# A change to a kernel

A Trainium2 kernel in Tile for eight cores. Each change is traced through the code before it is run; then its result is given, and at the end why.

## The inputs

From the reference program:

~~~python
kernel_name = 'mk_prb_d1_jaxref_r2_11a9bf'
_drawn_inputs = setup_float32
def setup_float32(seed: int=0):
    np.random.seed(seed)
    _w = jnp.asarray
    def _L0_attn_setup():
        import jax, jax.numpy as jnp
        import numpy as np
        B, S, E = (2, 1024, 512)
        H, W_SIZE = (16, 128)
        D = E // H
        key = jax.random.key(0)
        ks = jax.random.split(key, 7)
        std = 1.0 / np.sqrt(E)
        return {'x': jax.random.normal(ks[0], (B, S, E), dtype=jnp.float32), 'Wq': jax.random.normal(ks[1], (E, E), dtype=jnp.float32) * std, 'bq': jax.random.normal(ks[2], (E,), dtype=jnp.float32) * std, 'Wk': jax.random.normal(ks[3], (E, E), dtype=jnp.float32) * std, 'bk': jax.random.normal(ks[4], (E,), dtype=jnp.float32) * std, 'Wv': jax.random.normal(ks[5], (E, E), dtype=jnp.float32) * std, 'bv': jax.random.normal(ks[6], (E,), dtype=jnp.float32) * std}
    _L0_attn_in = _L0_attn_setup()
    def _L0_ffn_setup():
        import math
        import jax, jax.numpy as jnp
        import numpy as np
        CAPACITY_FACTOR = 1.25
        key = jax.random.key(0)
        ks = jax.random.split(key, 5)
        B, S, H, F, E = (4, 2048, 512, 512, 32)
        scale_in = 1.0 / math.sqrt(H)
        scale_mid = 1.0 / math.sqrt(F)
        return {'x': jax.random.normal(ks[0], (B, S, H), dtype=jnp.float32), 'w_router': jax.random.normal(ks[1], (H, E), dtype=jnp.float32) * scale_in, 'w_gate': jax.random.normal(ks[2], (E, H, F), dtype=jnp.float32) * scale_in, 'w_up': jax.random.normal(ks[3], (E, H, F), dtype=jnp.float32) * scale_in, 'w_down': jax.random.normal(ks[4], (E, F, H), dtype=jnp.float32) * scale_mid}
    _L0_ffn_in = _L0_ffn_setup()
    _d = {'L0_attn_x': _L0_attn_in['x'], 'L0_attn_Wq': _L0_attn_in['Wq'], 'L0_attn_bq': _L0_attn_in['bq'], 'L0_attn_Wk': _L0_attn_in['Wk'], 'L0_attn_bk': _L0_attn_in['bk'], 'L0_attn_Wv': _L0_attn_in['Wv'], 'L0_attn_bv': _L0_attn_in['bv'], 'L0_ffn_w_router': _L0_ffn_in['w_router'], 'L0_ffn_w_gate': _L0_ffn_in['w_gate'], 'L0_ffn_w_up': _L0_ffn_in['w_up'], 'L0_ffn_w_down': _L0_ffn_in['w_down']}
    _x0 = _d['L0_attn_x']
    _d['L0_attn_x'] = jax.random.normal(jax.random.fold_in(jax.random.key(0), 1), (8, 1024, 512), dtype=_x0.dtype)
    del _x0
    return _d
def setup_float32(seed=0):
    import zlib
    import numpy as np
    out = dict(_drawn_inputs(seed))
    spreads = {}
    factors = {'L0_attn_Wq': 2.833, 'L0_attn_bq': 8.0, 'L0_attn_bk': 8.0, 'L0_attn_bv': 8.0}
    for name, (base, spread) in spreads.items():
        noise = np.random.default_rng([zlib.crc32(name.encode()), seed]).standard_normal(out[name].shape)
        drawn = base * np.exp(spread * noise) if base else spread * noise
        out[name] = jnp.asarray(drawn.astype(out[name].dtype))
    for name, factor in factors.items():
        out[name] = (out[name] * factor).astype(out[name].dtype)
    return out
def setup_inputs():
    return {k: jnp.asarray(v).astype(jnp.bfloat16) for k, v in setup_float32(0).items()}
~~~

## The kernel

This version passes the check below. Lines that stand in the diff are not repeated here, as marked.

~~~python
from contextlib import ExitStack
import concourse.bass as bass
import concourse.tile as tile
from concourse import mybir
from concourse.kernels.custom_comms.operand import get_peer_info
from concourse.libnrt import ArmIdentity
from concourse.masks import make_identity
BF = mybir.dt.bfloat16
F32 = mybir.dt.float32
I32 = mybir.dt.int32
U32 = mybir.dt.uint32
ALU = mybir.AluOpType
ACTF = mybir.ActivationFunctionType
AX = mybir.AxisListType
P = 128
NB = 8
E = 512
H = 16
D = 32
NE = 32
EL = 4
C = 320
CR = 321
G8 = [list(range(8))]
SCALE = float(D) ** -0.5
CORES = {}
for _k in range(128):
    _a = ArmIdentity(_k, n=128)
    CORES[_a.logical] = _a.pa
def input_shard_spec():
    shard = ("core_a", "core_b", "hbm")
    return {
        "L0_ffn_w_gate": (shard, None, None),
        "L0_ffn_w_up": (shard, None, None),
        "L0_ffn_w_down": (shard, None, None),
    }
def kernel(tc, ins, outs):
    nc = tc.nc
    x = ins["L0_attn_x"]
    out = outs[0]
    xflat = x[:, :, :].rearrange("b s e -> (b s) e")
    oflat = out[:, :, :].rearrange("b s e -> (b s) e")
    pid_sp = nc.sync.partition_id()
    pid_v = nc.vector.partition_id()
    ctx = ExitStack()
    with ctx:
        const = ctx.enter_context(tc.tile_pool(name="const", bufs=1))
        big = ctx.enter_context(tc.tile_pool(name="big", bufs=1))
        work = ctx.enter_context(tc.tile_pool(name="work", bufs=2))
        ppool = ctx.enter_context(tc.tile_pool(name="pp", bufs=4))
        spsum = ctx.enter_context(tc.tile_pool(name="sps", bufs=2, space=bass.MemoryType.PSUM))
# ... lines 52 to 68 stand in the diff
        arena = big.tile([P, 34816], BF, name="arena")
# ... lines 70 to 76 stand in the diff
        c_ref = arena[:, 21760:23040].rearrange("p (g c) -> p g c", c=64)
        eqh = arena[:, 23040:24320].rearrange("p (g c) -> p g c", c=64)
        pl = arena[:, 29696:32256].rearrange("p (k g c) -> p k g c", k=2, c=64)
        def load_experts(els):
            for el in els:
                for k, n in enumerate(("w_gate", "w_up", "w_down")):
                    nc.sync.dma_start(out=wexp[:, el, k], in_=ins["L0_ffn_" + n][el, :, :].rearrange("(t p) f -> p t f", p=P))
        load_experts((0, 1))
        ident = const.tile([P, P], BF, name="ident")
        make_identity(nc, ident[:])
        ones = const.tile([P, P], BF, name="ones")
        nc.vector.memset(ones[:], 1.0)
        warm = const.tile([P, 1], F32, name="warm")
        nc.vector.memset(warm[:], 0.0)
# ... lines 91 to 145 stand in the diff
        wc = const.tile([P, 4, NE], F32, name="wc")
        csb = const.tile([P, NE], F32, name="csb")
        nc.vector.tensor_scalar(out=csb[:], in0=csum[:], scalar1=-1.0 / E, scalar2=None, op0=ALU.mult)
        nc.vector.tensor_tensor(out=wc[:], in0=wr[:], in1=csb[:].unsqueeze(1).to_broadcast([P, 4, NE]), op=ALU.add)
        whi = const.tile([P, 4, NE], BF, name="whi")
        nc.vector.tensor_copy(whi[:], wc[:])
        wlo = const.tile([P, 4, NE], BF, name="wlo")
        nc.vector.tensor_tensor(out=wlo[:], in0=wc[:], in1=whi[:], op=ALU.subtract)
        xT = ppool.tile([P, 4, NB * P], BF, name="xT", tag="pt")
        logit = big.tile([P, NB, NE], F32, name="logit")
        mx = big.tile([P, NB], F32, name="mx")
# ... lines 157 to 185 stand in the diff
        for b in range(NB):
            nc.tensor.matmul(cn[:], lhsT=ones[:, 0:NB], rhs=oneh[:, b, :], start=(b == 0), stop=(b == NB - 1))
        pay = big.tile([NB, P + NE], F32, name="pay")
        nc.vector.tensor_copy(pay[:, 0:P], ct[:])
        nc.vector.tensor_copy(pay[:, P:P + NE], cn[:])
        rec = big.tile([NB, 8, P + NE], F32, name="rec")
        with tc.collective(replica_groups=G8, shared_outs=[rec[:]], sems=1, stream="r") as cc:
# ... lines 193 to 237 stand in the diff
        slb = big.tile([P, 64], F32, name="slb")
        nc.vector.tensor_scalar(out=slb[:], in0=cps[:], scalar1=-512.0, scalar2=slot0[:, 0:1], op0=ALU.mult, op1=ALU.add)
        totm = big.tile([64, 64, EL], BF, name="totm")
        nc.vector.tensor_tensor(out=totm[:], in0=tri[0:64, 0:64].unsqueeze(2).to_broadcast([64, 64, EL]),
                                in1=tot[:].unsqueeze(1).to_broadcast([64, 64, EL]), op=ALU.mult)
# ... lines 243 to 248 stand in the diff
        nc.vector.tensor_reduce(out=red[:], in_=posm[:], axis=AX.X, op=ALU.add)
        sli = big.tile([P, 64], I32, name="sli")
        nc.vector.tensor_tensor(out=sli[:], in0=red[:], in1=slb[:], op=ALU.add)
        loi = big.tile([P, 64], I32, name="loi")
        nc.vector.tensor_scalar(out=loi[:], in0=sli[:], scalar1=63, scalar2=None, op0=ALU.bitwise_and)
        hii = big.tile([P, 64], I32, name="hii")
        nc.vector.tensor_scalar(out=hii[:], in0=sli[:], scalar1=6, scalar2=None, op0=ALU.logical_shift_right)
        lof = big.tile([P, 64], BF, name="lof")
        nc.vector.tensor_copy(lof[:], loi[:])
        hif = big.tile([P, 64], BF, name="hif")
        nc.vector.tensor_copy(hif[:], hii[:])
        nc.vector.tensor_tensor(out=eqh, in0=hif[:].unsqueeze(1).to_broadcast([P, 20, 64]),
# ... lines 261 to 345 stand in the diff
                    nc.tensor.matmul(vs[:], lhsT=selcol[:, jb, :], rhs=v1[:, jb, hh * 8:(hh + 1) * 8, :],
                                     start=(jb == 0), stop=(jb == NB - 1))
# ... lines 348 to 369 stand in the diff
                if jb < NB - 1:
                    nc.gpsimd.affine_select(out=pt[:, hs, 2 * P:3 * P], in_=pt[:, hs, 2 * P:3 * P], pattern=[[0, 8], [-1, P]],
                                            compare_op=ALU.is_ge, fill=1.0, base=0, channel_multiplier=1)
        def pv(ib):
            for hh in range(2):
                po = mm_tile([P, 8, D + 1])
                nc.tensor.matmul(po[:], lhsT=far[:, ib, :], rhs=stk[:, hh, :], start=True, stop=False, skip_group_check=True)
                for hl in range(8):
                    h = hh * 8 + hl
                    for kb in range(max(ib - 1, 0), min(ib + 2, NB)):
                        cc0 = (ib - kb + 1) * P
                        nc.tensor.matmul(po[:, hl, :], lhsT=pts[kb][:, h, cc0:cc0 + P], rhs=v1[:, kb, h, :],
                                         start=False, stop=(hl == 7 and kb == min(ib + 1, NB - 1)), skip_group_check=True)
                ri = work.tile([P, 8, 1], F32, name="ri")
                nc.vector.reciprocal(ri[:], po[:, :, D:D + 1])
                at = work.tile([P, 8, D], F32, name="at")
# ... lines 386 to 415 stand in the diff
                pg = mm_tile([P, C])
                for kt in range(4):
                    nc.tensor.matmul(pg[:], lhsT=wexp[:, el, 0, kt, ft * P:(ft + 1) * P], rhs=xgT[:, kt, el * C:(el + 1) * C],
                                     start=(kt == 0), stop=(kt == 3))
                pu = mm_tile([P, C])
                for kt in range(4):
                    nc.tensor.matmul(pu[:], lhsT=wexp[:, el, 1, kt, ft * P:(ft + 1) * P], rhs=xgT[:, kt, el * C:(el + 1) * C],
                                     start=(kt == 0), stop=(kt == 3))
                th = work.tile([P, C], BF, name="th")
                nc.scalar.activation(out=th[:], in_=pg[:], func=ACTF.Tanh, scale=0.5)
# ... lines 426 to 469 stand in the diff
~~~

## The check

Each version is built for the chip and then run in the instruction-level simulator with its race detector on. The run must end, and the outputs must be finite and agree with the reference within bounds. A version can fail by a data race, a semaphore race, a deadlock, NaN or inf, wrong values, a read of memory that it has not written, or a refusal by the build. The simulator fills memory that was never written with NaN and refuses most reads of bytes that still belong to an earlier tile. Tile gives a tile its slot at its first write; tiles of one tag take their slots in the order in which the code first writes them, while other ready work may be reordered; a deadlock over slots is found when the kernel is built.

## Change 1, to the kernel above

~~~diff
--- before.py
+++ after.py
@@ -52,17 +52,19 @@
         mpsum = ctx.enter_context(tc.tile_pool(name="mps", bufs=4, space=bass.MemoryType.PSUM))
         def mm_tile(shape, dt=F32):
             return mpsum.tile(shape, dt, name="mm", tag="mm")
+        man = ctx.enter_context(tc.manual_schedule(engines={mybir.EngineType.PE, mybir.EngineType.Activation,
+                                                            mybir.EngineType.DVE, mybir.EngineType.Pool}))
+        wr = const.tile([P, 4, NE], BF, name="wr")
+        nc.scalar.dma_start(out=wr[:], in_=ins["L0_ffn_w_router"][:, :].rearrange("(t p) e -> p t e", p=P))
         xs = big.tile([P, NB, E], BF, name="xs")
         for i in range(4):
             nc.sync.dma_start(
                 out=xs[:, 2 * i:2 * i + 2, :],
                 in_=x[bass.ds(pid_sp, 1), i * 256:(i + 1) * 256, :].rearrange("o (n p) e -> p (o n) e", p=P),
             )
-        wr = const.tile([P, 4, NE], BF, name="wr")
-        nc.scalar.dma_start(out=wr[:], in_=ins["L0_ffn_w_router"][:, :].rearrange("(t p) e -> p t e", p=P))
         wall = ppool.tile([P, 3, 4, E], BF, name="wall", tag="pt")
         for m, n in enumerate(("Wq", "Wk", "Wv")):
-            nc.scalar.dma_start(out=wall[:, m], in_=ins["L0_attn_" + n][:, :].rearrange("(t p) k -> p t k", p=P))
+            nc.sync.dma_start(out=wall[:, m], in_=ins["L0_attn_" + n][:, :].rearrange("(t p) k -> p t k", p=P))
         braw = const.tile([16, 3, D], BF, name="braw")
         for m, n in enumerate(("bq", "bk", "bv")):
             nc.sync.dma_start(out=braw[:, m, :], in_=ins["L0_attn_" + n][:].rearrange("(c d) -> c d", d=D))
@@ -70,7 +72,7 @@
         wexp = arena[:, 0:24576].rearrange("p (e m t f) -> p e m t f", e=EL, m=3, t=4)
         xg = arena[:, 24576:29696].rearrange("p (g f) -> p g f", g=10)
         xgT = arena[:, 29696:34816].rearrange("p (t s) -> p t s", t=4)
-        recv = arena[:, 0:32768].rearrange("p (b r f) -> p b r f", b=NB, r=8)
+        recv = arena[:, 18432:34816].rearrange("p (b r f) -> p b r f", b=4, r=8)
         lo_ref = arena[:, 12288:16384].rearrange("p (l c) -> p l c", c=64)
         oh = arena[:, 16384:20480].rearrange("p (l c) -> p l c", c=64)
         hi_ref = arena[:, 20480:21760].rearrange("p (a b c) -> p a b c", b=5, c=64)
@@ -91,55 +93,28 @@
         nc.scalar.activation(out=warm[:], in_=warm[:], func=ACTF.Exp)
         desc32 = const.tile([P, NE], F32, name="desc32")
         nc.gpsimd.iota(desc32[:], pattern=[[-1, NE]], base=NE, channel_multiplier=0, allow_small_or_imprecise_dtypes=True)
+        i8 = const.tile([P, 8], F32, name="i8")
+        nc.gpsimd.iota(i8[:], pattern=[[1, 8]], base=0, channel_multiplier=0, allow_small_or_imprecise_dtypes=True)
+        mhalf = const.tile([P, NB], F32, name="mhalf")
+        nc.gpsimd.memset(mhalf[:], -0.5)
+        tri = const.tile([P, P], BF, name="tri")
+        nc.gpsimd.affine_select(out=tri[:], in_=ones[:], pattern=[[1, P]], compare_op=ALU.is_gt, fill=0.0,
+                                base=0, channel_multiplier=-1)
+        iotap = const.tile([P, 1], F32, name="iotap")
+        nc.gpsimd.iota(iotap[:], pattern=[[0, 1]], base=0, channel_multiplier=1, allow_small_or_imprecise_dtypes=True)
+        nc.gpsimd.iota(lo_ref, pattern=[[1, 64], [0, 64]], base=0, channel_multiplier=0, allow_small_or_imprecise_dtypes=True)
+        nc.gpsimd.iota(hi_ref, pattern=[[8, 4], [1, 5], [0, 64]], base=0, channel_multiplier=0, allow_small_or_imprecise_dtypes=True)
         descb = const.tile([P, NE], BF, name="descb")
         nc.vector.tensor_copy(descb[:], desc32[:])
         identf = const.tile([P, P], F32, name="identf")
         nc.vector.tensor_copy(identf[:], ident[:])
-        tri = const.tile([P, P], BF, name="tri")
-        nc.gpsimd.affine_select(out=tri[:], in_=ones[:], pattern=[[1, P]], compare_op=ALU.is_gt, fill=0.0,
-                                base=0, channel_multiplier=-1)
-        onesf = const.tile([P, P], F32, name="onesf")
-        nc.gpsimd.memset(onesf[:], 1.0)
-        mhalf = const.tile([P, NB], F32, name="mhalf")
-        nc.gpsimd.memset(mhalf[:], -0.5)
         myc = const.tile([P, EL], F32, name="myc")
         nc.vector.tensor_copy(myc[:], desc32[:, bass.ds(pid_v * EL, EL)])
         slot0 = const.tile([P, 1], F32, name="slot0")
         nc.vector.tensor_scalar(out=slot0[:], in0=myc[:, 0:1], scalar1=512.0, scalar2=None, op0=ALU.mult)
-        nc.gpsimd.iota(lo_ref, pattern=[[1, 64], [0, 64]], base=0, channel_multiplier=0, allow_small_or_imprecise_dtypes=True)
-        nc.gpsimd.iota(hi_ref, pattern=[[8, 4], [1, 5], [0, 64]], base=0, channel_multiplier=0, allow_small_or_imprecise_dtypes=True)
-        nc.gpsimd.iota(c_ref, pattern=[[0, 20], [1, 64]], base=0, channel_multiplier=0, allow_small_or_imprecise_dtypes=True)
-        iotap = const.tile([P, 1], F32, name="iotap")
-        nc.gpsimd.iota(iotap[:], pattern=[[0, 1]], base=0, channel_multiplier=1, allow_small_or_imprecise_dtypes=True)
-        i8 = const.tile([P, 8], F32, name="i8")
-        nc.gpsimd.iota(i8[:], pattern=[[1, 8]], base=0, channel_multiplier=0, allow_small_or_imprecise_dtypes=True)
         before = const.tile([P, 8], F32, name="before")
         nc.vector.tensor_copy(before[:, 0:1], i8[:, bass.ds(pid_v, 1)])
         nc.vector.tensor_scalar(out=before[:], in0=i8[:], scalar1=before[:, 0:1], scalar2=None, op0=ALU.is_lt)
-        selcol = const.tile([P, NB, 40], BF, name="selcol")
-        nc.gpsimd.memset(selcol[:], 0.0)
-        for jb in range(NB):
-            nc.gpsimd.memset(selcol[:, jb, jb:jb + 1], 1.0)
-            nc.gpsimd.memset(selcol[:, jb, 32 + jb:33 + jb], 1.0)
-        far8 = const.tile([40, 4, NB], F32, name="far8")
-        nc.gpsimd.memset(far8[:], 0.0)
-        for r0 in (0, 32):
-            nc.gpsimd.iota(far8[r0:r0 + 8, 0, :], pattern=[[1, NB]], base=0, channel_multiplier=-1, allow_small_or_imprecise_dtypes=True)
-            fr = far8[r0:r0 + 8]
-            nc.vector.tensor_tensor(out=fr[:, 1], in0=fr[:, 0], in1=fr[:, 0], op=ALU.mult)
-            nc.vector.tensor_scalar(out=fr[:, 2], in0=fr[:, 1], scalar1=1.5, scalar2=None, op0=ALU.is_ge)
-        far = const.tile([40, NB, P], BF, name="far")
-        nc.vector.tensor_copy(far[:], far8[:, 2, :].unsqueeze(2).to_broadcast([40, NB, P]))
-        def rstd(dst, var, n):
-            nc.gpsimd.tensor_scalar(out=dst, in0=var, scalar1=1e-5, scalar2=None, op0=ALU.add)
-            nc.gpsimd.tensor_tensor(out=dst, in0=dst, in1=mhalf[:, 0:n], op=ALU.pow)
-        evac_n = [0]
-        def evac(dst, src):
-            evac_n[0] += 1
-            if evac_n[0] % 2:
-                nc.vector.tensor_copy(dst, src)
-            else:
-                nc.scalar.copy(dst, src)
         csum = mm_tile([P, NE])
         for kt in range(4):
             nc.tensor.matmul(csum[:], lhsT=ones[:], rhs=wr[:, kt, :], start=(kt == 0), stop=(kt == 3))
@@ -157,29 +132,72 @@
         m2 = big.tile([P, NB], F32, name="m2")
         t0 = big.tile([P, NB, NE], BF, name="t0")
         oneh = big.tile([P, NB, NE], BF, name="oneh")
-        for hf in range(2):
-            lg = mm_tile([P, 4, NE])
-            for b in range(4):
-                blk = 4 * hf + b
-                pt = mm_tile([P, 4, P], BF)
-                for kt in range(4):
-                    nc.tensor.transpose(pt[:, kt, :], xs[:, blk, kt * P:(kt + 1) * P], ident[:])
-                xv = xT[:, :, blk * P:(blk + 1) * P]
-                if b % 2:
-                    nc.vector.tensor_copy(xv, pt[:])
-                else:
-                    nc.scalar.copy(xv, pt[:])
-                for kt in range(4):
-                    for w in (whi, wlo):
-                        nc.tensor.matmul(lg[:, b, :], lhsT=xT[:, kt, blk * P:(blk + 1) * P], rhs=w[:, kt, :],
-                                         start=(kt == 0 and w is whi), stop=(kt == 3 and w is wlo))
+        xn = big.tile([P, NB, E], BF, name="xn", tag="xn")
+        xnT = big.tile([P, 4, NB * P], BF, name="xnT")
+        st = big.tile([P, NB, 6], F32, name="st")
+        mv = big.tile([P, NB, 2], F32, name="mv")
+        rs = big.tile([P, NB], F32, name="rs")
+        lgs = {}
+        def raw_transposes(blk):
+            pt = mm_tile([P, 4, P], BF)
+            for kt in range(4):
+                nc.tensor.transpose(pt[:, kt, :], xs[:, blk, kt * P:(kt + 1) * P], ident[:])
+            nc.scalar.copy(xT[:, :, blk * P:(blk + 1) * P], pt[:])
+        def route(blk):
+            hf, b = divmod(blk, 4)
+            if b == 0:
+                lgs[hf] = spsum.tile([P, 4, NE], F32, name="lg", tag="sp")
+            for kt in range(4):
+                for w in (whi, wlo):
+                    nc.tensor.matmul(lgs[hf][:, b, :], lhsT=xT[:, kt, blk * P:(blk + 1) * P], rhs=w[:, kt, :],
+                                     start=(kt == 0 and w is whi), stop=(kt == 3 and w is wlo))
+        def choose(hf):
+            lg = lgs[hf]
             hs = slice(4 * hf, 4 * hf + 4)
             nc.vector.tensor_reduce(out=mx[:, hs], in_=lg[:], axis=AX.X, op=ALU.max)
             nc.vector.tensor_tensor(out=t0[:, hs], in0=lg[:], in1=mx[:, hs].unsqueeze(2).to_broadcast([P, 4, NE]), op=ALU.is_equal)
-            nc.scalar.copy(logit[:, hs], lg[:])
             nc.vector.tensor_tensor(out=t0[:, hs], in0=t0[:, hs], in1=descb[:].unsqueeze(1).to_broadcast([P, 4, NE]), op=ALU.mult)
             nc.vector.tensor_reduce(out=m2[:, hs], in_=t0[:, hs], axis=AX.X, op=ALU.max)
             nc.vector.tensor_tensor(out=oneh[:, hs], in0=t0[:, hs], in1=m2[:, hs].unsqueeze(2).to_broadcast([P, 4, NE]), op=ALU.is_equal)
+            nc.scalar.copy(logit[:, hs], lg[:])
+        def stats(b):
+            nc.vector.bn_stats(st[:, b, :], xs[:, b, :])
+            nc.vector.bn_aggr(mv[:, b, :], st[:, b, :])
+        def rstd(dst, var, n):
+            nc.gpsimd.tensor_scalar(out=dst, in0=var, scalar1=1e-5, scalar2=None, op0=ALU.add)
+            nc.gpsimd.tensor_tensor(out=dst, in0=dst, in1=mhalf[:, 0:n], op=ALU.pow)
+        def normalise(b):
+            nc.vector.tensor_scalar(out=xn[:, b, :], in0=xs[:, b, :], scalar1=mv[:, b, 0:1], scalar2=rs[:, b:b + 1],
+                                    op0=ALU.subtract, op1=ALU.mult)
+        def xn_transposes(b):
+            pt = mm_tile([P, 4, P], BF)
+            for kt in range(4):
+                nc.tensor.transpose(pt[:, kt, :], xn[:, b, kt * P:(kt + 1) * P], ident[:])
+            nc.scalar.copy(xnT[:, :, b * P:(b + 1) * P], pt[:])
+        wT = ppool.tile([P, 3, 4, E], BF, name="wT", tag="pt")
+        def w_transposes(m, kt):
+            pt = mm_tile([P, 4, P], BF)
+            for et in range(4):
+                nc.tensor.transpose(pt[:, et, :], wall[:, m, et, kt * P:(kt + 1) * P], ident[:])
+            nc.scalar.copy(wT[:, m, kt, :], pt[:].rearrange("p a b -> p (a b)"))
+        raw_transposes(0)
+        raw_transposes(1)
+        for i in range(1, 4):
+            raw_transposes(2 * i)
+            route(2 * i - 2)
+            raw_transposes(2 * i + 1)
+            route(2 * i - 1)
+        stats(0)
+        stats(1)
+        stats(2)
+        stats(3)
+        choose(0)
+        rstd(rs[:, 0:4], mv[:, 0:4, 1], 4)
+        stats(4)
+        stats(5)
+        route(6)
+        route(7)
+        choose(1)
         ct = mm_tile([NB, P])
         nc.tensor.transpose(ct[:], m2[:], identf[:])
         cn = mm_tile([NB, NE])
@@ -193,45 +211,23 @@
             (rs0,) = cc.sems
             cc.remote_dma_broadcast_einops(rec[:], pay[:], remote_sem=rs0, repeat="R p f -> S p R f")
             cc.wait_inc(rs0, 16, acquire=[rec[:]])
-        xn = big.tile([P, NB, E], BF, name="xn", tag="xn")
-        xnT = big.tile([P, 4, NB * P], BF, name="xnT")
-        st = big.tile([P, NB, 6], F32, name="st")
-        mv = big.tile([P, NB, 2], F32, name="mv")
-        rs = big.tile([P, NB], F32, name="rs")
-        for i in range(4):
-            for b in (2 * i, 2 * i + 1):
-                nc.vector.bn_stats(st[:, b, :], xs[:, b, :])
-                nc.vector.bn_aggr(mv[:, b, :], st[:, b, :])
-            rstd(rs[:, 2 * i:2 * i + 2], mv[:, 2 * i:2 * i + 2, 1], 2)
-            for b in (2 * i, 2 * i + 1):
-                nc.vector.tensor_scalar(out=xn[:, b, :], in0=xs[:, b, :], scalar1=mv[:, b, 0:1], scalar2=rs[:, b:b + 1],
-                                        op0=ALU.subtract, op1=ALU.mult)
-                pt = mm_tile([P, 4, P], BF)
-                for kt in range(4):
-                    nc.tensor.transpose(pt[:, kt, :], xn[:, b, kt * P:(kt + 1) * P], ident[:])
-                nc.scalar.copy(xnT[:, :, b * P:(b + 1) * P], pt[:])
-        for b in range(NB):
-            nc.gpsimd.tensor_tensor(out=xs[:, b, :], in0=xs[:, b, :], in1=xn[:, b, :], op=ALU.add)
-        wT = ppool.tile([P, 3, 4, E], BF, name="wT", tag="pt")
-        for m in range(3):
-            for kt in range(4):
-                pt = mm_tile([P, 4, P], BF)
-                for et in range(4):
-                    nc.tensor.transpose(pt[:, et, :], wall[:, m, et, kt * P:(kt + 1) * P], ident[:])
-                nc.scalar.copy(wT[:, m, kt, :], pt[:].rearrange("p a b -> p (a b)"))
-        bias16 = const.tile([P, 3, 16], F32, name="bias16")
-        brep = const.tile([16, 3, 4, D], BF, name="brep")
-        nc.vector.tensor_copy(brep[:], braw[:].unsqueeze(2).to_broadcast([16, 3, 4, D]))
-        for m in range(3):
-            pt = mm_tile([P, 16], BF)
-            nc.tensor.transpose(pt[:], brep[:, m].rearrange("c j d -> c (j d)"), ident[0:16, 0:16])
-            nc.vector.tensor_copy(bias16[:, m, :], pt[:])
+        stats(6)
+        stats(7)
+        rstd(rs[:, 4:8], mv[:, 4:8, 1], 4)
+        nc.gpsimd.iota(c_ref, pattern=[[0, 20], [1, 64]], base=0, channel_multiplier=0, allow_small_or_imprecise_dtypes=True)
+        for kt in range(4):
+            w_transposes(0, kt)
+        for b in range(4):
+            normalise(b)
+        xn_transposes(0)
+        xn_transposes(1)
         cps = mm_tile([P, 64])
         for c in range(8):
             nc.tensor.transpose(cps[:, c * 8:(c + 1) * 8], rec[:, c, 0:P], identf[0:NB, 0:NB])
         eqm = big.tile([P, 64, EL], BF, name="eqm")
         nc.vector.tensor_tensor(out=eqm[:], in0=cps[:].unsqueeze(2).to_broadcast([P, 64, EL]),
                                 in1=myc[:].unsqueeze(1).to_broadcast([P, 64, EL]), op=ALU.is_equal)
+        xn_transposes(2)
         tot = mm_tile([64, EL])
         for el in range(EL):
             nc.tensor.matmul(tot[:, el:el + 1], lhsT=eqm[:, :, el], rhs=ones[:, 0:1], start=True, stop=True)
@@ -243,6 +239,7 @@
         pos = mm_tile([P, 64, EL])
         nc.tensor.matmul(pos[:], lhsT=tri[:], rhs=eqm[:], start=True, stop=False)
         nc.tensor.matmul(pos[:], lhsT=ones[0:64, :], rhs=totm[:], start=False, stop=True)
+        xn_transposes(3)
         posm = big.tile([P, 64, EL], F32, name="posm")
         nc.vector.scalar_tensor_tensor(out=posm[:], in0=pos[:], scalar=511.0, in1=eqm[:], op0=ALU.min, op1=ALU.mult)
         red = big.tile([P, 64], F32, name="red")
@@ -261,85 +258,146 @@
                                 in1=hi_ref.rearrange("p a b c -> p (a b) c"), op=ALU.is_equal)
         nc.vector.tensor_tensor(out=pl[:, 0], in0=eqh, in1=c_ref, op=ALU.mult)
         nc.vector.tensor_scalar(out=pl[:, 1], in0=eqh, scalar1=iotap[:, 0:1], scalar2=None, op0=ALU.mult)
-        tk = mm_tile([P, 2, 10])
-        plv = pl.rearrange("p k (g o) c -> p k g o c", o=2)
         for c0 in range(0, 64, 16):
             nc.vector.tensor_tensor(out=oh[:, :, c0:c0 + 16], in0=lof[:, c0:c0 + 16].unsqueeze(1).to_broadcast([P, 64, 16]),
                                     in1=lo_ref[:, :, c0:c0 + 16], op=ALU.is_equal)
-            for c in range(c0, c0 + 16):
-                for o in range(2):
-                    nc.tensor.matmul(tk[64 * o:64 * o + 64], lhsT=oh[:, :, c], rhs=plv[:, :, :, o, c], start=(c == 0), stop=(c == 63))
-        tks = big.tile([P, 10], F32, name="tks")
-        nc.vector.tensor_copy(tks[:], tk[:, 1])
+            normalise(4 + c0 // 16)
+            xn_transposes(4 + c0 // 16)
+        for kt in range(4):
+            w_transposes(1, kt)
+        bias16 = const.tile([P, 3, 16], F32, name="bias16")
+        brep = const.tile([16, 3, 4, D], BF, name="brep")
+        nc.scalar.copy(brep[:], braw[:].unsqueeze(2).to_broadcast([16, 3, 4, D]))
+        bp = mm_tile([P, 3, 16], BF)
+        for m in range(3):
+            nc.tensor.transpose(bp[:, m, :], brep[:, m].rearrange("c j d -> c (j d)"), ident[0:16, 0:16])
+        nc.scalar.copy(bias16[:], bp[:])
+        comb = const.tile([40, 2, 10], F32, name="comb")
+        nc.gpsimd.memset(comb[:], 0.0)
+        nc.gpsimd.affine_select(out=comb[:], in_=comb[:], pattern=[[-1, 2], [-2, 10]], compare_op=ALU.not_equal, fill=128.0,
+                                base=0, channel_multiplier=1)
+        nc.gpsimd.affine_select(out=comb[:], in_=comb[:], pattern=[[-1, 2], [-2, 10]], compare_op=ALU.not_equal, fill=1.0,
+                                base=-20, channel_multiplier=1)
+        plv = pl.rearrange("p k g c -> p (k g) c")
+        tk = mm_tile([40, 64])
+        for c in range(64):
+            nc.tensor.matmul(tk[:], lhsT=plv[:, :, c], rhs=oh[:, :, c], start=(c == 0), stop=(c == 63))
+        tks = big.tile([40, 64], F32, name="tks")
+        nc.vector.tensor_copy(tks[:], tk[:])
+        ti = mm_tile([P, 10])
+        for o in range(2):
+            nc.tensor.matmul(ti[64 * o:64 * o + 64, :], lhsT=tks[:], rhs=comb[:, o, :], start=True, stop=True)
         idx = big.tile([P, 10], U32, name="idx")
-        nc.vector.scalar_tensor_tensor(out=idx[:], in0=tk[:, 0], scalar=128.0, in1=tks[:], op0=ALU.mult, op1=ALU.add)
+        nc.vector.tensor_copy(idx[:], ti[:])
         load_experts((2, 3))
-        for g in range(10):
-            nc.gpsimd.indirect_dma_start(out=xg[:, g, :], out_offset=None, in_=xflat,
-                                         in_offset=bass.IndirectOffsetOnAxis(ap=idx[:, g:g + 1], axis=0))
+        stm = big.tile([P, 10, 6], F32, name="stm")
+        mvm = big.tile([P, 10, 2], F32, name="mvm")
+        rsm = big.tile([P, 10], F32, name="rsm")
+        def gather(g0, g1):
+            for g in range(g0, g1):
+                nc.gpsimd.indirect_dma_start(out=xg[:, g, :], out_offset=None, in_=xflat,
+                                             in_offset=bass.IndirectOffsetOnAxis(ap=idx[:, g:g + 1], axis=0))
+        def row_stats(g0, g1):
+            for g in range(g0, g1):
+                nc.vector.bn_stats(stm[:, g, :], xg[:, g, :])
+                nc.vector.bn_aggr(mvm[:, g, :], stm[:, g, :])
+            rstd(rsm[:, g0:g1], mvm[:, g0:g1, 1], g1 - g0)
+        def row_transposes(g0, g1):
+            for g in range(g0, g1):
+                xq = work.tile([P, E], BF, name="xq", bufs=3)
+                nc.vector.tensor_scalar(out=xq[:], in0=xg[:, g, :], scalar1=mvm[:, g, 0:1], scalar2=rsm[:, g:g + 1],
+                                        op0=ALU.subtract, op1=ALU.mult)
+                pt = mm_tile([P, 4, P], BF)
+                for kt in range(4):
+                    nc.tensor.transpose(pt[:, kt, :], xq[:, kt * P:(kt + 1) * P], ident[:])
+                nc.vector.tensor_copy(xgT[:, :, g * P:(g + 1) * P], pt[:])
         qT = big.tile([P, 4, NB * P], BF, name="qT")
         kT = big.tile([P, 4, NB * P], BF, name="kT")
-        vT = big.tile([P, 4, NB * P], BF, name="vT", tag="xn")
         xv = xnT[:].rearrange("p k (q j t) -> p k q j t", q=4, j=4)
-        for m, dst in ((0, qT), (1, kT), (2, vT)):
+        def project(m, dst, c0):
             dv = dst[:].rearrange("p q (t c) -> p c q t", c=16)
-            for c0 in range(0, 16, 2):
-                pt = mm_tile([P, 2, 4, 64])
-                for c2 in range(2):
-                    for kt in range(4):
-                        for j in range(4):
-                            nc.tensor.matmul(pt[32 * j:32 * j + 32, c2, :, :],
-                                             lhsT=wT[:, m, kt, (c0 + c2) * D:(c0 + c2 + 1) * D],
-                                             rhs=xv[:, kt, :, j, :], start=(kt == 0), stop=(kt == 3))
-                for c2 in range(2):
-                    c = c0 + c2
-                    if c2 or c0 % 4:
-                        nc.scalar.activation(out=dv[:, c], in_=pt[:, c2], func=ACTF.Identity, bias=bias16[:, m, c:c + 1])
-                    else:
-                        nc.vector.tensor_scalar(out=dv[:, c], in0=pt[:, c2], scalar1=bias16[:, m, c:c + 1], scalar2=None, op0=ALU.add)
-        v1 = big.tile([P, NB, H, D + 1], BF, name="v1")
-        nc.gpsimd.memset(v1[:, :, :, D:D + 1], 1.0)
-        for jb in range(NB):
-            pt = mm_tile([P, 4, P], BF)
-            for q in range(4):
-                nc.tensor.transpose(pt[:, q, :], vT[:, q, jb * P:(jb + 1) * P], ident[:])
-            evac(v1[:, jb, :, 0:D], pt[:].rearrange("p q (j d) -> p (q j) d", d=D))
+            pt = mm_tile([P, 2, 4, 64])
+            for c2 in range(2):
+                for kt in range(4):
+                    for j in range(4):
+                        nc.tensor.matmul(pt[32 * j:32 * j + 32, c2, :, :],
+                                         lhsT=wT[:, m, kt, (c0 + c2) * D:(c0 + c2 + 1) * D],
+                                         rhs=xv[:, kt, :, j, :], start=(kt == 0), stop=(kt == 3))
+            for c2 in range(2):
+                c = c0 + c2
+                if c2 or c0 % 4:
+                    nc.scalar.activation(out=dv[:, c], in_=pt[:, c2], func=ACTF.Identity, bias=bias16[:, m, c:c + 1])
+                else:
+                    nc.vector.tensor_scalar(out=dv[:, c], in0=pt[:, c2], scalar1=bias16[:, m, c:c + 1], scalar2=None, op0=ALU.add)
+        gather(0, 5)
+        selcol = const.tile([P, NB, 40], BF, name="selcol")
+        nc.gpsimd.memset(selcol[:], 0.0)
+        for r0 in (0, 32):
+            nc.gpsimd.affine_select(out=selcol[:], in_=selcol[:], pattern=[[1, NB], [-1, 40]], compare_op=ALU.not_equal, fill=1.0,
+                                    base=r0, channel_multiplier=0)
+        for c0 in range(0, 16, 2):
+            project(0, qT, c0)
+        for c0 in range(0, 6, 2):
+            project(1, kT, c0)
+        for kt in range(4):
+            w_transposes(2, kt)
+        row_stats(0, 3)
+        gather(5, 8)
+        row_stats(3, 5)
+        gather(8, 10)
+        for c0 in range(6, 16, 2):
+            project(1, kT, c0)
         pc = mm_tile([P, NB, NE])
         for b in range(NB - 1):
             nc.tensor.matmul(pc[:, b + 1:NB, :], lhsT=ones[:],
                              rhs=oneh[:, b:b + 1, :].to_broadcast([P, NB - 1 - b, NE]),
                              start=(b == 0), stop=False, skip_group_check=True)
+        nc.tensor.matmul(pc[:], lhsT=tri[:], rhs=oneh[:], start=False, stop=True, skip_group_check=True)
+        onesf = const.tile([1, P], F32, name="onesf")
+        nc.vector.memset(onesf[:], 1.0)
         cb = big.tile([1, 8, NE], F32, name="cb")
-        nc.vector.tensor_tensor(out=cb[:], in0=rec[0:1, :, P:P + NE], in1=before[0:1, :].unsqueeze(2).to_broadcast([1, 8, NE]), op=ALU.mult)
         cbs = big.tile([1, NE], F32, name="cbs")
-        nc.vector.tensor_reduce(out=cbs[:], in_=cb[:].rearrange("p c e -> p e c"), axis=AX.X, op=ALU.add)
-        bmy = mm_tile([P, NE])
-        nc.tensor.matmul(bmy[:], lhsT=onesf[0:1, :], rhs=cbs[:], start=True, stop=True)
-        nc.tensor.matmul(pc[:], lhsT=tri[:], rhs=oneh[:], start=False, stop=True, skip_group_check=True)
         bmys = big.tile([P, 1, NE], F32, name="bmys")
-        nc.vector.tensor_copy(bmys[:, 0], bmy[:])
         selp = big.tile([P, NB, NE], F32, name="selp")
-        nc.vector.tensor_tensor(out=selp[:], in0=pc[:], in1=bmys[:].to_broadcast([P, NB, NE]), op=ALU.add)
-        nc.vector.tensor_tensor(out=selp[:], in0=selp[:], in1=oneh[:], op=ALU.mult)
         gpos = big.tile([P, NB], F32, name="gpos")
-        nc.vector.tensor_reduce(out=gpos[:], in_=selp[:], axis=AX.X, op=ALU.add)
-        nc.vector.tensor_scalar(out=gpos[:], in0=gpos[:], scalar1=float(C), scalar2=float(CR * NE), op0=ALU.min, op1=ALU.add)
         yrow = big.tile([P, NB], U32, name="yrow")
-        nc.vector.scalar_tensor_tensor(out=yrow[:], in0=m2[:], scalar=-float(CR), in1=gpos[:], op0=ALU.mult, op1=ALU.add)
-        ex = selp
-        nc.vector.tensor_tensor(out=ex[:], in0=logit[:], in1=mx[:].unsqueeze(2).to_broadcast([P, NB, NE]), op=ALU.subtract)
-        nc.vector.tensor_tensor(out=ex[:], in0=ex[:], in1=rs[:].unsqueeze(2).to_broadcast([P, NB, NE]), op=ALU.mult)
-        nc.scalar.activation(out=ex[:], in_=ex[:], func=ACTF.Exp)
         gs = big.tile([P, NB], F32, name="gs")
-        nc.vector.tensor_reduce(out=gs[:], in_=ex[:], axis=AX.X, op=ALU.add)
         gate = big.tile([P, NB], F32, name="gate")
-        nc.vector.reciprocal(gate[:], gs[:])
+        def result_rows():
+            nc.vector.tensor_tensor(out=cb[:], in0=rec[0:1, :, P:P + NE], in1=before[0:1, :].unsqueeze(2).to_broadcast([1, 8, NE]), op=ALU.mult)
+            nc.vector.tensor_reduce(out=cbs[:], in_=cb[:].rearrange("p c e -> p e c"), axis=AX.X, op=ALU.add)
+            bmy = mm_tile([P, NE])
+            nc.tensor.matmul(bmy[:], lhsT=onesf[:], rhs=cbs[:], start=True, stop=True)
+            nc.vector.tensor_copy(bmys[:, 0], bmy[:])
+            nc.vector.tensor_tensor(out=selp[:], in0=pc[:], in1=bmys[:].to_broadcast([P, NB, NE]), op=ALU.add)
+            nc.vector.tensor_tensor(out=selp[:], in0=selp[:], in1=oneh[:], op=ALU.mult)
+            nc.vector.tensor_reduce(out=gpos[:], in_=selp[:], axis=AX.X, op=ALU.add)
+            nc.vector.tensor_scalar(out=gpos[:], in0=gpos[:], scalar1=float(C), scalar2=float(CR * NE), op0=ALU.min, op1=ALU.add)
+            nc.vector.scalar_tensor_tensor(out=yrow[:], in0=m2[:], scalar=-float(CR), in1=gpos[:], op0=ALU.mult, op1=ALU.add)
+            ex = selp
+            nc.vector.tensor_tensor(out=ex[:], in0=logit[:], in1=mx[:].unsqueeze(2).to_broadcast([P, NB, NE]), op=ALU.subtract)
+            nc.vector.tensor_tensor(out=ex[:], in0=ex[:], in1=rs[:].unsqueeze(2).to_broadcast([P, NB, NE]), op=ALU.mult)
+            nc.scalar.activation(out=ex[:], in_=ex[:], func=ACTF.Exp)
+            nc.vector.tensor_reduce(out=gs[:], in_=ex[:], axis=AX.X, op=ALU.add)
+            nc.vector.reciprocal(gate[:], gs[:])
+        far8 = const.tile([40, 3, NB], F32, name="far8")
+        far = const.tile([40, NB, P], BF, name="far")
         stk = const.tile([40, 2, 8 * (D + 1)], BF, name="stk")
         hi40 = const.tile([40, 2, 8 * (D + 1)], BF, name="hi40")
+        v1 = big.tile([P, NB, H, D + 1], BF, name="v1")
         base = xs
         pts = {}
+        def far_mask():
+            nc.gpsimd.memset(far8[:], 0.0)
+            nc.gpsimd.memset(stk[:], 0.0)
+            nc.gpsimd.memset(v1[:, :, :, D:D + 1], 1.0)
+            for r0 in (0, 32):
+                nc.gpsimd.iota(far8[r0:r0 + 8, 0, :], pattern=[[1, NB]], base=0, channel_multiplier=-1, allow_small_or_imprecise_dtypes=True)
+                fr = far8[r0:r0 + 8]
+                nc.gpsimd.tensor_tensor(out=fr[:, 1], in0=fr[:, 0], in1=fr[:, 0], op=ALU.mult)
+                nc.gpsimd.tensor_scalar(out=fr[:, 2], in0=fr[:, 1], scalar1=1.5, scalar2=None, op0=ALU.is_ge)
+            nc.vector.tensor_copy(far[:], far8[:, 2, :].unsqueeze(2).to_broadcast([40, NB, P]))
         def far_sums():
-            nc.gpsimd.memset(stk[:], 0.0)
             for hh in range(2):
                 vs = mm_tile([40, 8 * (D + 1)])
                 for jb in range(NB):
@@ -348,22 +406,27 @@
                 nc.vector.tensor_copy(hi40[:, hh, :], vs[:])
                 nc.vector.tensor_copy(stk[0:8, hh, :], hi40[0:8, hh, :])
                 nc.vector.tensor_tensor(out=stk[32:40, hh, :], in0=vs[32:40, :], in1=hi40[32:40, hh, :], op=ALU.subtract)
-        def s_unit(jb, hp):
+        def p_tile(jb):
+            if 3 <= jb < 6:
+                return arena[:, (jb - 3) * 6144:(jb - 2) * 6144].rearrange("p (h i) -> p h i", h=H)
+            t = ppool.tile([P, H, 3 * P], BF, name="pt", tag="pt")
+            return t[:]
+        def s_pair(jb, q):
             i0 = max(jb - 1, 0)
             n = (min(jb + 2, NB) - i0) * P
-            if hp == 0:
-                pts[jb] = ppool.tile([P, H, 3 * P], BF, name="pt", tag="pt")
+            if q == 0:
+                pts[jb] = p_tile(jb)
             pt = pts[jb]
-            sp = spsum.tile([P, 2, 512], F32, name="sp")
-            for r in range(2):
-                h = 2 * hp + r
-                pr = (h % 4) * D
-                nc.tensor.matmul(sp[:, r, 0:n], lhsT=kT[pr:pr + D, h // 4, jb * P:(jb + 1) * P],
-                                 rhs=qT[pr:pr + D, h // 4, i0 * P:i0 * P + n], start=True, stop=True)
+            sps = [spsum.tile([P, 2, 512], F32, name="sp", tag="sp") for _ in range(2)]
+            for r in range(4):
+                nc.tensor.matmul(sps[r // 2][:, r % 2, 0:n], lhsT=kT[r * D:(r + 1) * D, q, jb * P:(jb + 1) * P],
+                                 rhs=qT[r * D:(r + 1) * D, q, i0 * P:i0 * P + n], start=True, stop=True)
             c0 = (i0 - jb + 1) * P
-            nc.scalar.activation(out=pt[:, 2 * hp:2 * hp + 2, c0:c0 + n], in_=sp[:, :, 0:n], func=ACTF.Exp, scale=SCALE)
-            if hp % 4 == 3:
-                hs = slice(2 * hp - 6, 2 * hp + 2)
+            for u in range(2):
+                h = 4 * q + 2 * u
+                nc.scalar.activation(out=pt[:, h:h + 2, c0:c0 + n], in_=sps[u][:, :, 0:n], func=ACTF.Exp, scale=SCALE)
+            if q % 2:
+                hs = slice(4 * q - 4, 4 * q + 4)
                 if jb > 0:
                     nc.gpsimd.affine_select(out=pt[:, hs, 0:P], in_=pt[:, hs, 0:P], pattern=[[0, 8], [1, P]],
                                             compare_op=ALU.is_gt, fill=1.0, base=0, channel_multiplier=-1)
@@ -386,30 +449,20 @@
                 nc.vector.tensor_tensor(out=at[:], in0=po[:, :, 0:D], in1=ri[:].to_broadcast([P, 8, D]), op=ALU.mult)
                 bs = base[:, ib, hh * 256:(hh + 1) * 256]
                 nc.vector.tensor_tensor(out=bs, in0=at[:].rearrange("p h d -> p (h d)"), in1=bs, op=ALU.add)
-        s_todo = [(jb, hp) for jb in range(NB) for hp in range(H // 2)]
-        def s_some(n):
+        s_todo = [(jb, q) for jb in range(NB) for q in range(4)]
+        def s_some(n=1):
             for _ in range(n):
                 if s_todo:
-                    s_unit(*s_todo.pop(0))
+                    s_pair(*s_todo.pop(0))
         ybuf = nc.dram_tensor("ybuf", [8, EL, CR, E], BF)
-        done = 0
-        stm = big.tile([P, 10, 6], F32, name="stm")
-        mvm = big.tile([P, 10, 2], F32, name="mvm")
-        rsm = big.tile([P, 10], F32, name="rsm")
+        row_transposes(0, 3)
+        row_stats(5, 8)
+        result_rows()
+        for b in range(NB):
+            nc.gpsimd.tensor_tensor(out=xs[:, b, :], in0=xs[:, b, :], in1=xn[:, b, :], op=ALU.add)
+        far_mask()
+        S_IN_MOE = 12
         for el in range(EL):
-            g1 = (el * C + C - 1) // P
-            for g in range(done, g1 + 1):
-                xq = work.tile([P, E], BF, name="xq", bufs=3)
-                nc.vector.bn_stats(stm[:, g, :], xg[:, g, :])
-                nc.vector.bn_aggr(mvm[:, g, :], stm[:, g, :])
-                rstd(rsm[:, g:g + 1], mvm[:, g, 1:2], 1)
-                nc.vector.tensor_scalar(out=xq[:], in0=xg[:, g, :], scalar1=mvm[:, g, 0:1], scalar2=rsm[:, g:g + 1],
-                                        op0=ALU.subtract, op1=ALU.mult)
-                pt = mm_tile([P, 4, P], BF)
-                for kt in range(4):
-                    nc.tensor.transpose(pt[:, kt, :], xq[:, kt * P:(kt + 1) * P], ident[:])
-                evac(xgT[:, :, g * P:(g + 1) * P], pt[:])
-            done = g1 + 1
             hT = work.tile([P, 4, CR], BF, name="hT")
             nc.vector.memset(hT[:, :, C:CR], 0.0)
             for ft in range(4):
@@ -426,44 +479,65 @@
                 sg = work.tile([P, C], BF, name="sg")
                 nc.vector.scalar_tensor_tensor(out=sg[:], in0=th[:], scalar=1.0, in1=pg[:], op0=ALU.add, op1=ALU.mult)
                 nc.vector.scalar_tensor_tensor(out=hT[:, ft, 0:C], in0=sg[:], scalar=0.5, in1=pu[:], op0=ALU.mult, op1=ALU.mult)
-                if el > 0:
-                    s_some(2)
+                if ft < 3:
+                    s_some()
+                if ft == 1 and el == 0:
+                    row_stats(8, 10)
+            if el < EL - 1:
+                row_transposes(*((3, 5), (5, 8), (8, 10))[el])
             ys = work.tile([107, 3, E], BF, name="ys")
             hv = hT[:].rearrange("p t (m c) -> p t c m", c=3)
             for c in range(3):
                 py = mm_tile([P, E])
                 for ft in range(4):
                     nc.tensor.matmul(py[0:107, :], lhsT=hv[:, ft, c, :], rhs=wexp[:, el, 2, ft, :], start=(ft == 0), stop=(ft == 3))
-                evac(ys[:, c, :], py[0:107, :])
+                if c == 1:
+                    nc.scalar.copy(ys[:, c, :], py[0:107, :])
+                else:
+                    nc.vector.tensor_copy(ys[:, c, :], py[0:107, :])
             dst = ybuf[:, el, :, :].rearrange("r (m c) h -> r m (c h)", c=3)
             with tc.collective(replica_groups=G8, shared_outs=[dst], sems=1, stream="y") as cc:
                 (s,) = cc.sems
                 cc.remote_dma_broadcast_einops(dst, ys[:].rearrange("p c h -> p (c h)"), remote_sem=s,
                                                repeat="R p f -> S R p f")
                 cc.wait_inc(s, 16, acquire=[dst])
+        vT = big.tile([P, 4, NB * P], BF, name="vT", tag="xn")
+        for c0 in range(0, 16, 2):
+            project(2, vT, c0)
+            s_some()
+        for jb in range(NB):
+            pt = mm_tile([P, 4, P], BF)
+            for q in range(4):
+                nc.tensor.transpose(pt[:, q, :], vT[:, q, jb * P:(jb + 1) * P], ident[:])
+            nc.vector.tensor_copy(v1[:, jb, :, 0:D], pt[:].rearrange("p q (j d) -> p (q j) d", d=D))
+        far_sums()
         yg = big.tile([P, NB, E], BF, name="yg", tag="xn")
         for b in range(NB):
             nc.gpsimd.indirect_dma_start(out=yg[:, b, :], out_offset=None, in_=ybuf[:, :, :, :].rearrange("r e s h -> (r e s) h"),
                                          in_offset=bass.IndirectOffsetOnAxis(ap=yrow[:, b:b + 1], axis=0))
-        far_sums()
+        def finish_tile(cc, s, ib):
+            bs = base[:, ib, :]
+            nc.vector.scalar_tensor_tensor(out=bs, in0=yg[:, ib, :], scalar=gate[:, ib:ib + 1], in1=bs, op0=ALU.mult, op1=ALU.add)
+            for arm in tc.SwitchCoreId([mybir.EngineType.Pool], n=128):
+                rank = arm.logical % 8
+                root = arm.logical - rank
+                to = get_peer_info(arm.pa, CORES[root])
+                cc.remote_dma(recv[:, ib % 4, rank, :], bs, remote_sem=s, pid=to.peer_pid, routing_id=to.peer_routing_id,
+                              dma_engine_mask=to.peer_dma_mask)
+                if rank == 0:
+                    n = sum(bin(get_peer_info(CORES[root + k], arm.pa).peer_dma_mask).count("1") for k in range(8))
+                    cc.wait_inc(s, n, acquire=[recv[:, ib % 4]])
+            (nc.sync if ib % 2 else nc.scalar).dma_start(out=out[:, ib * P:(ib + 1) * P, :].rearrange("b p e -> p b e"), in_=recv[:, ib % 4])
         pv_done = 0
-        with tc.collective(replica_groups=G8, shared_outs=[recv], sems=8, stream="o") as cc:
-            for ib in range(NB):
-                while pv_done < min(ib + 2, NB):
-                    while s_todo and s_todo[0][0] <= pv_done + 1:
-                        s_some(1)
-                    pv(pv_done)
-                    pv_done += 1
-                bs = base[:, ib, :]
-                nc.vector.scalar_tensor_tensor(out=bs, in0=yg[:, ib, :], scalar=gate[:, ib:ib + 1], in1=bs, op0=ALU.mult, op1=ALU.add)
-                s = cc.sems[ib]
-                for arm in tc.SwitchCoreId([mybir.EngineType.Pool], n=128):
-                    rank = arm.logical % 8
-                    root = arm.logical - rank
-                    to = get_peer_info(arm.pa, CORES[root])
-                    cc.remote_dma(recv[:, ib, rank, :], bs, remote_sem=s, pid=to.peer_pid, routing_id=to.peer_routing_id,
-                                  dma_engine_mask=to.peer_dma_mask)
-                    if rank == 0:
-                        n = sum(bin(get_peer_info(CORES[root + k], arm.pa).peer_dma_mask).count("1") for k in range(8))
-                        cc.wait_inc(s, n, acquire=[recv[:, ib]])
-                (nc.sync if ib % 2 else nc.scalar).dma_start(out=out[:, ib * P:(ib + 1) * P, :].rearrange("b p e -> p b e"), in_=recv[:, ib])
+        for ib0, n in ((0, 4), (4, 2), (6, 2)):
+            ibs = range(ib0, ib0 + n)
+            with tc.collective(replica_groups=G8, shared_outs=[recv[:, ib0 % 4:ib0 % 4 + n]], sems=n, stream="o",
+                               alternate_barrier_sems=(ib0 == 4)) as cc:
+                for ib in ibs:
+                    while pv_done <= ib:
+                        while s_todo and s_todo[0][0] <= pv_done + 1:
+                            s_some()
+                        pv(pv_done)
+                        pv_done += 1
+                        s_some(2)
+                    finish_tile(cc, cc.sems[ib - ib0], ib)
~~~

### Trace

1. Hunks in order.
- Setup: `manual_schedule` on PE, Activation, DVE and Pool; `wr` DMA first; `wall` DMA moves to SP.
- Arena: `recv` shrinks from 0:32768 to 18432:34816 with four row blocks.
- Constants: iotas, `tri`, `mhalf` reordered; `onesf`, `selcol`, `far8` leave; `evac` removed.
- Routing: helpers; `lg` takes PSUM tag `sp`; `xT` evacuated by ACT.
- Statistics, normalisation and transposes interleaved with the index work; `rstd` in fours.
- Index: `tk` becomes [40,64], then a second matmul with `comb` gives `ti`.
- Gathers in parts; `project`, `result_rows`, `far_mask` become functions.
- Scores: `s_pair` over four heads, two `sp` tiles; blocks 3 to 5 put in the arena.
- MoE: `row_transposes` one expert ahead; v projection moves after MoE.
- Output: three collectives of 4, 2, 2 semaphores over four `recv` blocks, one with `alternate_barrier_sems`.

2. Names. Is a removed helper still called? `evac` had callers in the v, `xgT` and `ys` code; all now name `nc.vector.tensor_copy` or `nc.scalar.copy`. `onesf` is now [1,P], memset before `result_rows` uses `lhsT=onesf[:]` against `cbs` [1,32]. `rstd` stands before its first call and `mhalf` is memset earlier on Pool. `c_ref` is filled after the first collective, before `pl[:, 0]` reads it. No dangling name.

3. PSUM space. `sp` is [P,2,512] F32, 4 KiB, two banks, times two; `mm` is four banks. Total 8. `lg` at 512 B fits an `sp` slot.

4. In-order engines and slots: does any first write need a slot that only later code frees? `lgs[0]` starts at route(0) and `lgs[1]` at route(4), while `choose(0)` comes after: two live in two slots. `s_pair(0,0)` comes long after both are read. For `mm`, `pc` is live across `row_transposes(0, 3)`, whose three tiles are each copied out by DVE, and then `bmy`. Slots come from a free pool, so `bmy` takes one released by a transpose copy while `pc` is held. `cps` lives beside `xn_transposes(2)` and `tot`, then ends at `slb` before `pos`. Never more than four needed.

5. Tag `pt`, four slots of 12288 B: `wall`, `xT`, `wT`, then probabilities. MoE runs `s_some()` for ft 0..2, 3 per expert, 12 in all, which is jb 0,1,2 with q 0..3. pt0 takes the fourth slot; pt1 and pt2 take those of `xT` (last read in route(7)) and `wall` (last read in `w_transposes(2, kt)`). `wT` stays for `project(2, ...)`. The next eight units are jb 3 and 4 in the arena. In the output loop: after pv(0) units (5,0),(5,1); pv(1) (5,2),(5,3); pv(2),(3) jb 6; pv(4),(5) jb 7. pt6 takes `wT`'s slot, free after project(2). pt7 starts after pv(4), and pt0 was last read by pv(1). pv(6) needs jb 7, complete. No slot cycle.

6. Arena probability tiles. Block 3 is 0:6144, 4 is 6144:12288, 5 is 12288:18432, exactly experts 0, 1, 2 of `wexp` (3*4*512=6144). They are written after the MoE loop. `recv` starts at 18432, so a remote write cannot touch block 5. Edge columns: for jb=0, c0=128 and n=256, and pv(0) reads cc0=128 for kb=0; for kb=1, cc0=0, written by i0=0, c0=0. Only written bytes are read.

7. Is the new index arithmetic right? `plv[:, :, c]` is [P,40]: rows 0..19 are chunk c times match, rows 20..39 are partition times match. `oh[:, :, c]` is [P,64]. `comb` fills 128 where p = o+2g and 1 where p = 20+o+2g. `ti[64*o+l, g]` = 128*chunk + partition for slot 128g+64o+l. For g=2, o=1: rows 5 and 25, which is slot 320, the first of expert 1 since `hi_ref` row 5 is 8. Values stay at most 8191, exact in F32. Unused slots give 0, a legal row. The two `ti` matmuls write different quadrants, so neither clears the other's bits.

8. `selcol`: jb - col + r0 = 0 fills 1 at col = jb and 32+jb, as the removed memsets did. `far8` squares and compares on Pool over the same partitions the iota wrote, so the Trainium skill's warning about another Q7 core's partitions does not apply; SBUF operands only. `bp` transposes write three 16-element runs of BF at 32-byte offsets, even and aligned, and nothing accumulates there.

9. Row readiness. Expert 0 reads columns 0:320, g 0..2, transposed before the loop. Expert 1 reads up to 640, g ≤ 4, done at the end of el=0. Expert 2 reaches g=7 and expert 3 g=9, done after el=1 and el=2. Statistics 8..9 come at el=0, ft=1. `xgT` overwrites `pl` only after the `tk` matmuls.

10. Score matmuls. The four row tiles r=0..3 write `sps[r // 2][:, r % 2]`, four different banks; n is at most 384. The Trainium skill's collision between row tiles in one bank does not arise. Reuse of an `sp` slot waits for the Exp reading it.

11. Tag `xn`: `xn` is last read by the Pool adds before MoE; `vT` is first written after MoE; `yg` after the `vT` transposes. Pool reaches the gathers after PE and DVE have earlier work only. No cycle.

12. Reuse of `recv`. Tile 4 goes to block 0, also tile 0's. Can a peer write before the root's out DMA has read it? The second collective names `recv[:, 0:2]` in `shared_outs`, so the root's readiness for it follows the accesses of tiles 0 and 1, and on in-order Pool also `cc.wait_inc` for tiles 0..3. The third names `recv[:, 2:4]` likewise. The slices match ib0 % 4 and n.

13. Barrier semaphores. Non-root cores wait for no data in stream `o`, so a fast core may announce collective 2 while another still waits in collective 1. `alternate_barrier_sems=(ib0 == 4)` separates those. Could collective 3, back on the first set, meet a wait of collective 1? Passing 2 requires every core's announcement of 2, made on Pool after its own wait in 1. That closes it, as far as the printed lines show; the builder's internals are not printed. Data semaphores reused between collectives are consumed on the root before it announces the next.

14. Does ACT block in a ring? The even out DMA on ACT waits for the root's `wait_inc(ib)`, which needs every core's tile ib; each sends that before its own ACT DMA of ib. No ring. Non-root cores copy `recv` bytes that weights, `xg` and `xgT` have all written, so no unwritten read.

15. Space: `tks` grows to 256 B, `comb` adds 80 B, `far8` shrinks; small.

16. Weighing: no fault found. The riskiest access is the second use of `recv` blocks, closed by `shared_outs=[recv[:, ib0 % 4:ib0 % 4 + n]]` with the alternate barrier set. The remaining doubt is a semaphore race in that barrier. A pass is expected.

Verdict before the run: it passes the check (chance of passing: 80 in 100).

### Result

The version passed the check.

## Why change 1 passed

A near version deadlocked:

~~~text
concourse.bass_interp.DeadlockException: Deadlock detected!
Tile pt_1905 (needed by I-1912, InstActivation from kernel.py::427) is waiting for a slot of tag 'pt' (without tag= or offset=, a tile's tag is its name) of pool 'pp' (bufs=4); all of that tag's slots are held by pt_1354, pt_1516, pt_1685, wT_197.
Tile sp_1949 (needed by I-1951, InstMatmult from kernel.py::422) is waiting for a slot of tag 'sp' (without tag= or offset=, a tile's tag is its name) of pool 'sps' (bufs=2); all of that tag's slots are held by sp_1906, sp_1907.
If the tiles on a line above must be live at the same time, raise bufs= for their tag or give some of them another tag.
[cut]
~~~

From that version to this one:

~~~diff
--- before.py
+++ after.py
@@ -408,6 +408,6 @@
                 nc.vector.tensor_tensor(out=stk[32:40, hh, :], in0=vs[32:40, :], in1=hi40[32:40, hh, :], op=ALU.subtract)
         def p_tile(jb):
-            if 4 <= jb < 7:
-                return arena[:, (jb - 4) * 6144:(jb - 3) * 6144].rearrange("p (h i) -> p h i", h=H)
+            if 3 <= jb < 6:
+                return arena[:, (jb - 3) * 6144:(jb - 2) * 6144].rearrange("p (h i) -> p h i", h=H)
             t = ppool.tile([P, H, 3 * P], BF, name="pt", tag="pt")
             return t[:]
~~~

The tightest place is tag `pt`, `bufs=4`, when the v projection begins. The twelve MoE units are score blocks 0 to 2; their three tiles and `wT` then fill the slots. `wT` is read until `project(2, vT, 14)`, and block 0's tile until `pv(1)`, which needs `v1` and so the finished projection.

The eight `s_some()` calls among the projections issue blocks 3 and 4. `if 3 <= jb < 6:` puts both in the arena, over weights of experts 0 and 1 that are no longer needed, so neither asks for a slot. Block 5 is in the arena too. Block 6 comes after the projection and block 7 after `pv(4)`, when `wT` and block 0's tile are free.

The near version had `4 <= jb < 7`, so block 3 asked the pool. Its message lists `pt_1354, pt_1516, pt_1685, wT_197` as holders. In this pool only `p_tile` names a tile `pt`, so these are blocks 0, 1 and 2, and `wT`. The Exp I-1912 cannot write `pt_1905`, so `sp_1906` and `sp_1907` stay held. The next unit's matmul I-1951 waits for `sp_1949`, and the later projections that would release `wT` stand behind it on PE.

The rule, from the message and the code: an in-order engine must not meet a tile whose slot is freed only by work that stands behind it, on that engine or on another engine that waits for it. Here the Exp on ACT waits for PE's later projections, and PE waits for that Exp.

The trace in hindsight. Step 5 decided it: the units among the projections are blocks 3 and 4, "in the arena", with `wT` still held.

Step 12 is false in "on in-order Pool also `cc.wait_inc` for tiles 0..3": as called here, `wait_inc` itself holds no engine. The out DMA's read of `recv` waits, and the next collective's writes follow that read.

Step 13's "consumed on the root before it announces the next" has no printed support: the second collective names only `recv[:, 0:2]`, not blocks 2 and 3. Its barrier argument rests on unprinted builder code; the simulator pass settles that doubt for this run only.

Step 8 left out `memset(far8[:])`, start 0, against the `iota` at start 32: different Q7 cores write partitions 32 to 39. On a chip, not run.

To carry over. When score tiles are split between a slot pool and reused memory, list the units issued before the old holders' last reads, and check that each of them finds a slot without waiting for work that stands behind it on one of its engines.
